# A change to a kernel

A Trainium2 kernel in raw Bass. Each change is traced through the code before it is run; then its result is given, and at the end why.

## The inputs

The reference program's inputs, by name, type and shape:

~~~text
x: float32 [32, 64, 128]
ctx_1024: float32 [32, 1601, 128]
mask_BxS2_bk0: bool [32, 1601]
L0_xattn_ln_x_g: float32 [128]
L0_xattn_ln_x_b: float32 [128]
L0_xattn_ln_l_g: float32 [128]
L0_xattn_ln_l_b: float32 [128]
L0_xattn_Wq: float32 [128, 1024]
L0_xattn_Wkv: float32 [128, 2048]
L0_xattn_Wout: float32 [1024, 128]
L0_xattn_ln_o_g: float32 [128]
L0_xattn_ln_o_b: float32 [128]
L0_attn_Wq: float32 [128, 128]
L0_attn_bq: float32 [128]
L0_attn_Wk: float32 [128, 128]
L0_attn_bk: float32 [128]
L0_attn_Wv: float32 [128, 128]
L0_attn_bv: float32 [128]
L0_attn_Wo: float32 [128, 128]
L0_attn_bo: float32 [128]
L0_attn_slopes: float32 [16]
L0_ffn_clip_x: float32 [1]
L0_ffn_clip_down: float32 [1]
L0_ffn_w_gate: float32 [352, 128]
L0_ffn_w_up: float32 [352, 128]
L0_ffn_w_down: float32 [128, 352]
~~~

## The kernel

This version passes the check below. Parts that the changes do not touch are left out, as marked.

~~~python
import collections
from contextlib import ExitStack
import numpy as np
import concourse.bass as bass
from concourse import mybir
F32 = mybir.dt.float32
F16 = mybir.dt.float16
BF16 = mybir.dt.bfloat16
U8 = mybir.dt.uint8
I32 = mybir.dt.int32
I8 = mybir.dt.int8
ALU = mybir.AluOpType
ACT = mybir.ActivationFunctionType
AX = mybir.AxisListType
B, M, N, D, H, E = 32, 64, 1601, 128, 16, 64
HQ = H * M
PAIRS = B // 2
P = 128
HALF = HQ // 2
LAG = 2
# ... lines 21 to 26 left out
FPAD = 384
# ... lines 28 to 41 left out
class Plan:
    def __init__(self, first, split, at):
        self.own = False
# ... lines 45 to 55 left out
        self.STEPS = len(self.steps)
# ... lines 57 to 62 left out
        odd, inner = self.of_batch(1, at["ODD"]), self.of_queries(at["NEXT"]) + self.of_batch(0, at["EVEN"])
# ... lines 64 to 105 left out
WHOLE = Plan(0, ({0}, {0}), dict(
    STATS={14: (0, 5), 15: (5, 9), 16: (9, 13)}, AGGR=17, RSTD=18, XHAT=20, MASK=21,
    START=dict(QP=[-3, -3], QC=[-2, -2], QL=[-1, -1], T=[0.5, 1.5, 2.5, 3.5], MAX=[11 + m // 3 + 0.5 * (m % 3 > 0) for m in range(32)], MT=23),
    ODD=dict(T=[0.5, 1.5, 2.5, 3.5], MAX=[11 + m // 3 + 0.5 * (m % 3 > 0) for m in range(32)], MT=23),
    NEXT=dict(QP=[5.5, 6.5], QC=[24.5, 26.5], QL=[33.5, 35.5]),
    EVEN=dict(T=[28.5, 29.5, 30.5, 31.5], MAX=[39 + m // 3 + 0.5 * (m % 3 > 0) for m in range(32)], MT=51), XV={8: (0, 3), 9: (3, 6), 10: (6, 9), 11: (9, 11), 12: (11, 13)},
    RDEN=(8, 8),
    MOVE=28, ST1=[10, 11, 14, 15], YN=[13, 17], XB=18, ST2=19, M0=21, P0=21, X1=22, X1B=23, M1=22, P1=23, XH=24, XHT=25, XHT_OUT=26, QKV=27, QKV_OUT=28,
    VBLK=29, KEXP=30, SC=34, ALIBI=[35, 37], SMAX=37, SHIFT=38, EXP=40, PT=[41, 43], PT_OUT=[42, 44],
    PV=45, CX=47, CXT=48, CXT_OUT=49, WO=50, X2=51, P2=51))
WINDOW = Plan(N - 400, ({0, 1, 2, 3, 4}, {0, 1, 2, 3, 4}), dict(
    STATS={4: (0, 4)}, AGGR=4, RSTD=5, XHAT=6, MASK=7,
    START=dict(QP=[-3, -3], QC=[-2, -2], QL=[-1, -1], T=[-2.5], MAX=[1, 1, 2, 2, 3, 3, 4, 4], MT=4.25),
    ODD=dict(T=[0], MAX=[2.5, 3, 3, 3.5, 4, 4, 4.5, 5], MT=6), AHEAD=[15.5],
    NEXT=dict(QP=[0, 0.5], QC=[1.5, 6.5], QL=[8.5, 9.5]),
    EVEN=dict(T=[7.5], MAX=[10.5, 11, 11, 11.5, 12, 12, 12.5, 13], MT=14.25), XV={2: (0, 4)},
    RDEN=(3, 7), MOVE=11, ST1=[3, 4, 5, 6], YN=[7, 7], XB=8, ST2=8, M0=9, P0=9, X1=10, X1B=20, M1=10, P1=11,
    XH=12, XHT=13, XHT_OUT=13, QKV=14, QKV_OUT=14, VBLK=15, KEXP=15.5, SC=17, ALIBI=[18, 20], SMAX=21, SHIFT=23, EXP=24,
    PT=[24, 25], PT_OUT=[24, 25], PV=26, CX=27, CXT=28, CXT_OUT=28, WO=29, X2=30, P2=31.5))
class Drain:
    def __init__(self, own, at):
# ... lines 127 to 138 stand in the diff
    es = ExitStack()
    with es:
        sb = lambda name, shape, dt: es.enter_context(nc.sbuf_tensor(name, shape, dt))
        def happened(value):
# ... lines 143 to 158 left out
        s_last_den = es.enter_context(nc.semaphore("last_den"))
        s_last_rden = es.enter_context(nc.semaphore("last_rden"))
# ... lines 161 to 189 left out
        s_ffn_done = es.enter_context(nc.semaphore("ffn_done"))
# ... lines 191 to 206 left out
        s_latents_moved = es.enter_context(nc.semaphore("latents_moved"))
        s_xb_ready = es.enter_context(nc.semaphore("xb_ready"))
        s_x1b_ready = es.enter_context(nc.semaphore("x1b_ready"))
# ... lines 210 to 217 left out
        s_amaxes = es.enter_context(nc.semaphore("amaxes"))
        s_x2_centred = es.enter_context(nc.semaphore("x2_centred"))
        s_x2_stored = es.enter_context(nc.semaphore("x2_stored"))
# ... lines 221 to 246 left out
        s_xf_ready = es.enter_context(nc.semaphore("xf_ready"))
        s_tsc_shifted = es.enter_context(nc.semaphore("tsc_shifted"))
        s_uc_copied = es.enter_context(nc.semaphore("uc_copied"))
        s_ul_copied = es.enter_context(nc.semaphore("ul_copied"))
        s_st1_done = es.enter_context(nc.semaphore("st1_done"))
# ... lines 252 to 256 left out
        s_x2_ready = es.enter_context(nc.semaphore("x2_ready"))
# ... lines 258 to 311 left out
        wvF = sb("wvF", [P, 2, HQ], F32)
        wout_sb = sb("wout_sb", [P, 8, D], F32)
        arena = sb("arena", [P, 14336], F32)
        x2_all = sb("x2_all", [P, PAIRS, D], F32)
        xf_all = sb("xf_all", [P, PAIRS, D], F32)
        amax = sb("amax", [P, PAIRS], F32)
# ... lines 318 to 337 left out
        z_c = words(0, 2, HQ)
        z_l = words(2048, 2, HQ)
        u_first = words(4096, HQ)
        rdenb = words(5120, 8, 2 * M)
        y_n = words(6144, 8, 2 * M)
# ... lines 343 to 395 left out
        fwT = sb("fwT", [P, 2, FPAD], BF16)
# ... lines 397 to 406 left out
        x2 = sb("x2", [P, D], F32)
# ... lines 408 to 418 left out
        sel = sb("sel", [P, E], F32)
# ... lines 420 to 422 left out
        bank = [es.enter_context(nc.psum_tensor(f"bank{k}", [P, 512], F32)) for k in range(8)]
        ubank, sbank, jbank, abank = bank[0:2], bank[2:4], bank[4:6], bank[6:8]
# ... lines 425 to 434 left out
        LATE_JOBS = sorted(((kind, k) for kind in ("wv", "lt", "aw") for k, at in enumerate(LATE[kind]) if at is not None),
                           key=lambda j: LATE[j[0]][j[1]])
        LATE_BY_ACT = ("wv", "aw")
# ... lines 438 to 441 left out
        def late_done(kind, k):
            by_act = kind in LATE_BY_ACT
            count = sum((j in LATE_BY_ACT) == by_act for j, _ in LATE_JOBS[:late_made(kind, k)])
# ... lines 445 to 451 left out
        def heads_of(t, half, odd):
            at = HALF * odd + 256 * half
            return t[:, :, at:at + 256]
# ... lines 455 to 459 left out
        def background(plan, i, since, s, tail):
            for back in range(2):
                if since > back:
                    tail(plan, i - 1 - back, s + back * 2 * plan.STEPS)
        def drain_pairs(plan, tail, first, end):
            for s in range(first, end):
                if plan is WINDOW:
                    tail(BEFORE_LAST, PAIRS - 2, s)
                tail(LAST_PAIR, PAIRS - 1, s)
        def tail_banks(plan):
            return jbank if plan.own else abank
# ... lines 471 to 477 stand in the diff
        def on_dve(m):
            return m + 1 - on_pool(m)
        block = es.enter_context(nc.Block())
        @block.sync
        def _(sp):
# ... lines 483 to 506 left out
            def den_rows(b, par, pair):
                sp.wait_ge(s_ul_copied, 2 * b + 2)
                sp.wait_ge(s_uc_copied, 2 * b + 2)
                if happened(b):
                    sp.wait_ge(s_rden_ready, b)
                sp.dma_start(dcol[:, 0, :], z_c[127:128, par, :]).then_inc(s_den_col, 16)
                if par == 0:
                    sp.wait_ge(s_latents_moved, pair + 1)
                sp.dma_start(dcol[:, 1, :], z_l[127:128, par, :]).then_inc(s_den_col, 16)
# ... lines 516 to 520 left out
            def rden_spread(b, par):
                sp.wait_ge(s_den_stored, 16 * b + 16)
                row = den_dram[par, :].rearrange("(h c q) -> h c q", h=2, q=M)
                for odd in range(2):
                    sp.dma_start(rdenb[E * odd:E * odd + E, :, M * par:M * par + M], row[odd].partition_broadcast(E)).then_inc(s_den_loaded, 16)
# ... lines 526 to 544 left out
            def load_ffn():
                sp.wait_ge(s_qk_moved[1], 32 * PAIRS - 32)
# ... lines 547 to 550 left out
            def attention(plan):
# ... lines 552 to 554 left out
                sp.dma_start(lat[:, 4:PAIRS, :], x_pairs[:, 4:PAIRS, :]).then_inc(s_in_lat_rest, 16)
# ... lines 556 to 560 left out
                sp.dma_start(wout_sb[:, :, :], wout.rearrange("(c p) n -> p c n", p=P)).then_inc(s_in_wout, 16)
# ... lines 562 to 636 left out
        def _(pool):
# ... lines 638 to 722 left out
            def tail(plan, p, s):
# ... lines 724 to 735 left out
                if s == at["X1B"]:
                    pool.wait_ge(s_x1_ready, p + 1)
                    if happened(p):
                        pool.wait_ge(s_x2_ready, p)
# ... lines 740 to 745 left out
                if s == at["P2"]:
# ... lines 747 to 752 left out
                    if not plan.own:
                        pool.wait_ge(s_x2_centred, p + 1)
                        pool.wait_ge(s_rstd_b, p + 1)
                        g.tensor_tensor(xf_all[:, bass.ds(p, 1), :].rearrange("p o d -> p (o d)"), x2c[:, :], srs[:, 2:3].to_broadcast([P, D]), ALU.mult).then_inc(s_xf_ready, 1)
                        g.tensor_copy(x2_all[:, bass.ds(p, 1), :].rearrange("p o d -> p (o d)"), x2[:, :]).then_inc(s_x2_stored, 1)
            def attention(plan):
# ... lines 759 to 773 left out
                def body(i, since, last):
                    for s in range(2 * plan.STEPS):
# ... lines 776 to 784 left out
                        background(plan, i, since, s, tail)
# ... lines 786 to 789 left out
                    if since:
                        tail(plan, i - 1, 2 * plan.STEPS - 0.5)
                    if last:
                        low_probs(plan, i, 1, plan.STEPS - 1)
                    if since > 1:
                        tail(plan, i - 2, 4 * plan.STEPS - 0.5)
                body(0, 0, False)
                body(1, 1, False)
# ... lines 798 to 804 stand in the diff
            with pool.If(pool.value_load(early_flag[0:1, 0:1], min_val=0, max_val=1) == 0):
# ... lines 806 to 812 stand in the diff
            for j in range(4):
                pool.wait_ge(s_h8_ready, j + 1)
                part = slice(512 * j, 512 * j + 512)
                g.tensor_copy(hq[:, 2, part], h8[:, 2, part]).then_inc(s_hq_ready, 1)
            for j in range(2):
                pool.wait_ge(s_y_scaled, j + 1)
                pool.wait_ge(s_x2_stored, PAIRS - 1)
                g.tensor_tensor(yout[:, j, :], yout[:, j, :], x2_all[:, 4 * j:4 * j + 4, :].rearrange("p a d -> p (a d)"), ALU.add).then_inc(s_y_pool, 1)
        @block.scalar
        def _(act):
            a = nc.scalar
            act.dma_start(mask8[:, :], mask).then_inc(s_in_mask, 16)
            for n, w in enumerate((lnl_g, lnl_b, lnx_g, lnx_b)):
# ... lines 826 to 847 left out
            def setup(plan):
                for kind, k in SETUP:
# ... lines 850 to 852 left out
                    if kind == "mask":
                        view = lambda r, c0, c1: bk[0:r, c0 * B:c1 * B].rearrange("p (c b) -> p b c", b=B)
                        tail = P if plan.PAIRED else plan.TAIL
# ... lines 856 to 860 left out
                    if kind == "wq":
                        a.activation(wq_h[:, HALF * k:HALF * k + HALF], bk[:, :], ACT.Copy, scale=Q_IN).then_inc(s_wq_hi, 1)
# ... lines 863 to 866 left out
            def late_weights(s):
# ... lines 868 to 873 left out
                for kind, k in late_at(s):
# ... lines 875 to 877 left out
                    if kind == "wv":
                        a.activation(wvF[:, k // 2, HALF * (k % 2):HALF * (k % 2) + HALF], bk[:, :], ACT.Copy).then_inc(s_late_act, 1)
# ... lines 880 to 883 left out
            def prep(plan, i, last, t):
                n = 0 if i is None else i + 1
                for job in plan.jobs(i, last):
# ... lines 887 to 896 left out
                    if job.kind == "QC":
# ... lines 898 to 900 left out
                        for odd in range(2):
                            dst = heads_of(qkc_h if i is None else qkn_h, job.index, odd)
                            a.activation(dst, by_batch(both[odd]), ACT.Identity, bias=ident[:, 127:128]).then_inc(s_qk_hi, 1)
                    if job.kind == "QL":
                        for odd in range(2):
                            a.activation(heads_of(qkl_h, job.index, odd), by_batch(both[odd]), ACT.Copy).then_inc(s_qk_hi, 1)
            def probs(plan, i, k, t, part):
# ... lines 908 to 910 left out
                if part == 1:
                    if (k, t) in plan.SPLIT:
# ... lines 913 to 915 left out
                        a.activation(p_all[0:r, (plan.halves_made(0, k, t) - 1) % 2, :], sbank[t % SRING][0:r, :], ACT.Exp, bias=bias).then_inc(s_probs_ready, 1)
# ... lines 917 to 924 left out
                else:
                    a.activation(p32[0:r, slot, :], sbank[t % SRING][0:r, :], ACT.Exp, bias=bias).then_inc(s_probs_ready, 1)
            def copy_context_part(plan, b, pair, k, h):
# ... lines 928 to 930 left out
                a.activation(z_c[:, k, HALF * h:HALF * h + HALF], ubank[h][:, :], ACT.Copy).then_inc(s_uc_copied, 1)
            def copy_latents_part(plan, b, pair, k, h):
                act.wait_ge(s_values_done, b * plan.STEPS + min(h + 1, plan.LAT))
                if k == 0 and happened(pair):
                    act.wait_ge(s_latents_moved, pair)
                dst = u_first if k == 0 else z_l[:, 1, :]
                a.activation(dst[:, HALF * h:HALF * h + HALF], ubank[h][:, :], ACT.Copy).then_inc(s_ul_copied, 1)
            def move_latents(p):
                act.wait_ge(s_ul_copied, 4 * p + 2)
                if happened(2 * p):
                    act.wait_ge(s_yn_done, 2 * p)
                a.activation(z_l[:, 0, :], u_first, ACT.Copy).then_inc(s_latents_moved, 1)
# ... lines 943 to 947 left out
            def drained(plan, p, s):
                self_exp(plan, p, s)
                tail(plan, p, s)
            def tail(plan, p, s):
# ... lines 952 to 982 left out
            def attention(plan):
# ... lines 984 to 1016 left out
                drain_pairs(plan, drained, 0, 12)
# ... lines 1018 to 1022 left out
            drain_pairs(None, drained, 12, DRAIN_STEPS)
# ... lines 1024 to 1031 left out
            for m in range(12):
# ... lines 1033 to 1040 left out
                else:
                    if on_dve(m) > 2:
                        act.wait_ge(s_h_ready, on_dve(m) - 2)
                    a.activation(sil[:, on_dve(m) % 2, :], bank[2 + m % 3][:, :], ACT.Silu, scale=sgu[:, 0, c:c + 1]).then_inc(s_silu_ready, 1)
            for j in range(4):
                act.wait_ge(s_h8_ready, j + 1)
                part = slice(512 * j, 512 * j + 512)
                a.activation(hq[:, 0:2, part], h8[:, 0:2, part], ACT.Copy).then_inc(s_hq_act, 1)
        @block.tensor
        def _(pe):
            mm = nc.tensor.matmul
# ... lines 1052 to 1058 left out
            for k in range(2):
                mm(setup_bank("wq", k)[:, :], fold_map[:, 3, :], wq_sb[:, HALF * k:HALF * k + HALF], start=True, stop=True).then_inc(s_setup_made, 1)
# ... lines 1061 to 1101 left out
            def ffn_weights(plan, t):
                for n, kind, k in ffn_at(t):
                    bk = jbank[n % 2]
                    if n < 2:
                        pe.wait_ge(s_jobs_taken, plan.base(PAIRS - 1) + sum(j.banks for j in plan.LAST))
                    else:
                        pe.wait_ge(s_ffn_done, n - 1)
# ... lines 1109 to 1124 left out
            def make(plan, i, last, job):
# ... lines 1126 to 1139 left out
                if job.kind == "QP":
# ... lines 1141 to 1146 left out
                    for c in range(4 * job.index, 4 * job.index + 4):
                        to, heads = bk[:, (c % 4) * P:(c % 4) * P + P], slice(c * P, c * P + P)
# ... lines 1149 to 1151 left out
                if job.kind in ("QC", "QL"):
                    cl = ("QC", "QL").index(job.kind)
                    if i is None:
                        pe.wait_ge(s_setup_dve, setup_done("wk", 2 * cl + 1))
                        pe.wait_ge(s_mask_made, 1)
                    pe.wait_ge(s_jobs_taken, plan.through(i, last, "QP", None, job.index))
                    for c in range(4 * job.index, 4 * job.index + 4):
                        to = slice((c % 4) * M, (c % 4) * M + M)
# ... lines 1160 to 1163 left out
                if job.kind == "MAX":
                    hq_tile, part = divmod(job.index, plan.PARTS)
# ... lines 1166 to 1172 left out
                    col = slice(hq_tile * P, hq_tile * P + P)
# ... lines 1174 to 1214 left out
            def values(plan, i, k, t):
# ... lines 1216 to 1226 left out
                if tile == 0 and happened(2 * b - 1 + max(halves)):
                    pe.wait_ge(s_uc_copied, 2 * b - 1 + max(halves))
                if tile == 1:
                    pe.wait_ge(s_ul_copied, 2 * b + max(halves) + 1)
# ... lines 1231 to 1244 left out
            def before_self_scores(plan, p, s):
                if s == plan.at["SC"]:
# ... lines 1247 to 1249 left out
                    if not plan.own:
                        pe.wait_ge(s_vblk_ready, p + 1)
                        if happened(p):
                            pe.wait_ge(s_x2_ready, p)
            def transposed_group(m):
                to = (*ubank, *abank)[m]
                if m < 2:
                    pe.wait_ge(s_uc_copied, 2 * B)
                    pe.wait_ge(s_ul_copied, 2 * B)
                if m >= 2:
                    pe.wait_ge(s_x2_ready, PAIRS - 1)
                for c in range(4):
                    pair = 4 * m + c
# ... lines 1263 to 1279 stand in the diff
                        pe.wait_ge(s_latents_moved, p + 1)
                        if not happened(p):
                            pe.wait_ge(*late_done("lt", 2))
                        if happened(p) and not plan.own:
                            pe.wait_ge(s_self_scores, 2 * p - 1)
                    if q == 2 and happened(p) and not plan.own:
                        pe.wait_ge(s_self_scores, 2 * p)
                        if at["X2"] < 2 * plan.STEPS:
                            pe.wait_ge(s_x2_ready, p)
                    for c in (2 * q, 2 * q + 1):
                        for cl, z in enumerate((z_c, z_l)):
                            for odd in range(2):
                                head, col = (2 * c + odd) * E, HALF * odd + c * M
                                op = mm((one, two)[q // 2][E * odd:E * odd + E, (c % 4) * P:(c % 4) * P + P], wvF[:, cl, head:head + E],
                                        z[:, :, col:col + M], start=cl == 0, stop=cl == 1)
                    if q in (1, 3):
                        op.then_inc(s_st1_done, 1)
                if plan.own:
                    for m in (m for m in range(3) if XFT_AT[m] == s):
                        transposed_group(m)
# ... lines 1300 to 1306 stand in the diff
                    pe.wait_ge(s_yn_done, 2 * p + 2)
                    pe.wait_ge(s_in_wout, 16)
                    for c in range(8):
                        op = mm(one[:, 0:D], y_n[:, c, :], wout_sb[:, c, :], start=c == 0, stop=c == 7)
                    op.then_inc(s_attn_a, 1)
                if s == at["XHT"]:
                    pe.wait_ge(s_xh_ready, p + 1)
                    nc.tensor.transpose(one[:, 0:P], xh[:, :], ident[:, :]).then_inc(s_attn_a, 1)
                if s == at["QKV"]:
                    pe.wait_ge(s_xhT_ready, p + 1)
                    mm(one[:, 0:P], awT[:, 0, :], xhT[:, :], start=True, stop=True)
                    op = mm(two[:, 0:P] if plan.own else one[:, P:2 * P], awT[:, 1, :], xhT[:, :], start=True, stop=True)
                    if plan.own:
                        op.then_inc(s_last_key, 1)
                    for k in range(2):
                        for half in range(2):
                            op = mm((sbank[0] if plan.own else one)[64 * half:64 * half + 64, (2 + k) * P:(3 + k) * P], xhT[:, k * M:k * M + M], awT[:, 2, :], start=True, stop=True)
                    op.then_inc(s_attn_a, 1)
                if s == at["SC"]:
                    for hf in range(2):
                        rws = slice(64 * hf, 64 * hf + 64)
                        for k in range(2):
                            op = mm(scores_banks(plan)[hf][64 * k:64 * k + 64, :], qT[rws, k * M:k * M + M], kexp[rws, k, :, :], start=True, stop=True)
                        op.then_inc(s_attn_b, 1)
                for m in (m for m in range(2) if s in at["PT"] and at["PT"][m] == s):
# ... lines 1332 to 1338 stand in the diff
                        op = nc.tensor.transpose(probs_bank(plan, m)[:, c * P:c * P + P], tsc[:, 2 * hp:2 * hp + 2, :].rearrange("p h k -> p (h k)"), ident[:, :])
                    op.then_inc(s_attn_b, 1)
                for g in (g for g in range(2) if plan.own and at["PV"][g] == s):
                    pe.wait_ge(s_pT_ready, 2 * p + g + 1)
                    pe.wait_ge(s_vblk_ready, p + 1)
                    for hp in range(4 * g, 4 * g + 4):
                        for k in range(2):
                            op = mm(two[64 * k:64 * k + 64, 18 * hp:18 * hp + 18], pT[:, hp, k * M:k * M + M], vblk[:, k, hp, :], start=True, stop=True)
                    if g == 1:
                        op.then_inc(s_attn_b, 1)
                if s == at["PV"]:
                    pe.wait_ge(s_pT_ready, 2 * p + 2)
                    pe.wait_ge(s_vblk_ready, p + 1)
                    for k in range(2):
                        for hp in range(8):
                            op = mm(two[64 * k:64 * k + 64, 18 * hp:18 * hp + 18], pT[:, hp, k * M:k * M + M], vblk[:, k, hp, :], start=True, stop=True)
                    op.then_inc(s_attn_b, 1)
                if s == at["CXT"]:
                    pe.wait_ge(s_cx_ready, p + 1)
                    nc.tensor.transpose(two[:, 0:P], cx[:, :], ident[:, :]).then_inc(s_attn_b, 1)
# ... lines 1359 to 1367 stand in the diff
                    prep(plan, None, False, t)
                    prep(plan, None, False, t + 0.25)
                    prep(plan, None, False, t + 0.5)
                def body(i, since, last):
                    for s in range(2 * plan.STEPS):
# ... lines 1373 to 1377 left out
                        if t >= LAG:
                            values(plan, i, k, t - LAG)
                        elif since or k == 1:
                            values(plan, i - 1 + k, 1 - k, t - LAG + plan.STEPS)
                        prep(plan, i, last, s + 0.25)
                        prep(plan, i, last, s + 0.5)
                        background(plan, i, since, s, tail)
# ... lines 1385 to 1390 left out
                pe.wait_ge(*late_done("lt", 3))
                with pe.Fori(2, PAIRS - 1) as i:
                    body(i, 2, False)
# ... lines 1394 to 1401 stand in the diff
            with pe.If(pe.value_load(early_flag[0:1, 0:1], min_val=0, max_val=1) == 0):
                attention(WINDOW)
            with pe.Else():
                attention(WHOLE)
            drain_pairs(None, drained, 12, DRAIN_STEPS)
            pe.wait_ge(s_uc_copied, 2 * B)
            transposed_group(3)
            pe.wait_ge(s_amax_ready, 1)
# ... lines 1410 to 1416 stand in the diff
                if c == 0:
                    pe.wait_ge(s_xqT_ready, tg + 1)
                if happened(m - 2):
                    pe.wait_ge(s_silu_ready, m - 2)
                if m - 3 in POOL_TILES:
                    pe.wait_ge(s_up_copied, on_pool(m - 3))
                elif m >= 3:
# ... lines 1424 to 1433 stand in the diff
                for c4 in range(4):
                    for c, (f0, n) in enumerate(FC):
                        at = (4 * j + c4) * P
                        op = mm(bank[(0, 1, 2, 3)[j]][:, c4 * D:c4 * D + D], hq[0:n, c, at:at + P], fwdT[0:n, c, :], start=c == 0, stop=c == 2)
                op.then_inc(s_down_made, 1)
        @block.vector
        def _(dve):
            v = nc.vector
            def link(op):
                link.count += 1
                op.then_inc(s_dve_link, 1)
                dve.wait_ge(s_dve_link, link.count)
# ... lines 1446 to 1464 left out
            v.tensor_reduce(early[0:B, 0:1], mask8[:, 0:WINDOW.FIRST], AX.X, ALU.max).then_inc(s_early_max, 1)
# ... lines 1466 to 1468 left out
            v.tensor_reduce(early[0:1, 1:2], setup_bank("early", 0)[0:1, 0:B], AX.X, ALU.max).then_inc(s_early_top, 1)
# ... lines 1470 to 1479 left out
            def setup(plan):
                latents_centred(0)
                for kind, k in SETUP_LO:
# ... lines 1483 to 1490 left out
                    if kind == "wk":
                        dve.wait_ge(s_wk_hi, k + 1)
                        part = slice(4 * (k % 2), 4 * (k % 2) + 4)
# ... lines 1494 to 1527 left out
            def ffn_weights(t):
# ... lines 1529 to 1546 left out
                for n, kind, k in ffn_at(t):
                    bk = jbank[n % 2]
                    dve.wait_ge(s_ffn_made, n + 1)
                    if kind == "fw":
                        v.tensor_copy(fwT[:, k, 0:FF], bk[:, :].bitcast(BF16)[:, 0:FF]).then_inc(s_ffn_done, 1)
                    if kind == "fwd":
                        v.tensor_copy(fwdT[:, 0:2, :].rearrange("p c d -> p (c d)"), bk[:, :].bitcast(BF16)[:, 0:2 * P])
                        v.tensor_copy(fwdT[0:96, 2, :], bk[0:96, :].bitcast(BF16)[:, 2 * P:3 * P]).then_inc(s_ffn_done, 1)
                    if kind == "wd":
                        v.tensor_copy(wdrow[:, :], bk[:, 0:D]).then_inc(s_ffn_done, 1)
# ... lines 1557 to 1578 left out
            def prep(plan, i, last, t):
                n = 0 if i is None else i + 1
                for job in plan.jobs(i, last):
# ... lines 1582 to 1592 left out
                    if job.kind == "QP":
                        dve.wait_ge(s_qk_hi, n * QJOBS + QP_HI[job.index])
                        part = lambda q: q[:, 4 * job.index:4 * job.index + 4, :].rearrange("p c t -> p (c t)")
                        v.scalar_tensor_tensor(part(q_l), bk[:, :], Q_OUT, part(q_h), ALU.mult, ALU.subtract).then_inc(s_jobs_taken, 1)
                    if job.kind == "QC":
                        for odd in range(2):
                            dve.wait_ge(s_qk_hi, n * QJOBS + QC_HI[job.index] + odd)
                            hi, lo = (qkc_h, qkc_l) if i is None else (qkn_h, qkn_l)
                            v.scalar_tensor_tensor(heads_of(lo, job.index, odd), by_batch(both[odd]), ident[:, 127:128], heads_of(hi, job.index, odd), ALU.add, ALU.subtract).then_inc(s_jobs_taken, 1)
                    if job.kind == "QL":
                        for odd in range(2):
                            dve.wait_ge(s_qk_hi, n * QJOBS + QL_HI[job.index] + odd)
                            v.tensor_tensor(heads_of(qkl_l, job.index, odd), by_batch(both[odd]), heads_of(qkl_h, job.index, odd), ALU.subtract).then_inc(s_jobs_taken, 1)
                    if job.kind == "MAX":
                        hq_tile, part = divmod(job.index, plan.PARTS)
                        width = 512 if part < plan.PARTS - 1 else plan.KEYS - 512 * part + M
                        v.tensor_reduce(mx[:, hq_tile, part:part + 1], bk[:, 0:width], AX.X, ALU.max).then_inc(s_jobs_taken, 1)
                        if job.index == 8 * plan.PARTS - 1:
                            dve.wait_ge(s_jobs_taken, g + 1)
                            v.tensor_reduce(negm[:, :], mx[:, :, 0:plan.PARTS], AX.X, ALU.max, negate=True).then_inc(s_negm_ready, 1)
# ... lines 1613 to 1618 left out
            def normalise(plan, b, k, t):
                if t == plan.at["RDEN"][k]:
# ... lines 1621 to 1623 left out
                    v.tensor_reduce(rcol[:, :], dcol[:, :, :].rearrange("p z c -> p c z"), AX.X, ALU.add).then_inc(s_dsum_ready, 1)
                    dve.wait_ge(s_dsum_ready, b + 1)
                    v.reciprocal(rcol[:, :], rcol[:, :]).then_inc(s_rden_ready, 1)
# ... lines 1627 to 1632 left out
            def self_context(plan, p, s):
                at, two = plan.at, tail_banks(plan)[1]
                if s == at["CX"]:
                    dve.wait_ge(s_attn_b, p * 7 + 5)
                    src = two[:, 0:8 * 18].rearrange("p (a b e) -> p a b e", b=2, e=AE + 1)
                    v.reciprocal(sden[:, :, :].unsqueeze(3), src[:, :, :, AE:AE + 1]).then_inc(s_sden_ready, 1)
# ... lines 1639 to 1641 left out
            def second_norm(plan, p, s):
                if s == plan.at["XH"]:
                    dve.wait_ge(s_rstd_a, p * 2 + 2)
                    centred(xh[:, :], x1[:, :], 1).then_inc(s_xh_ready, 1)
            def drained(plan, p, s):
                self_context(plan, p, s)
                second_norm(plan, p, s)
                tail(plan, p, s)
                final(plan, p, s)
            def tail(plan, p, s):
# ... lines 1652 to 1659 stand in the diff
                        dve.wait_ge(s_den_loaded, 64 * p + 32)
                    else:
                        dve.wait_ge(s_den_loaded, 64 * p + 64)
                    if plan.own:
# ... lines 1664 to 1670 stand in the diff
                if s == at["X1"]:
                    dve.wait_ge(s_moments_a, p * 2 + 1)
                    v.scalar_tensor_tensor(t1[:, :], projected, smv[:, 0, 0:1], rows["go"][:, :], ALU.subtract, ALU.mult).then_inc(s_x1_link, 1)
                    dve.wait_ge(s_rstd_a, p * 2 + 1)
# ... lines 1675 to 1677 left out
                if s == at["M1"]:
                    dve.wait_ge(s_x1_ready, p + 1)
                    moments(x1[:, :], 1).then_inc(s_moments_a, 1)
                if s == at["VBLK"]:
# ... lines 1682 to 1698 left out
                for hf in (hf for hf in range(2) if s in at["ALIBI"] and at["ALIBI"][hf] == s):
# ... lines 1700 to 1702 left out
                    if plan.own:
                        part, top = tsc[:, 8 * hf:8 * hf + 8, :], smax[:, 8 * hf:8 * hf + 8]
                        dve.wait_ge(s_self_scores, 2 * p + 1 + hf)
                        v.tensor_reduce(top, part, AX.X, ALU.max).then_inc(s_smax_ready, 1)
                        dve.wait_ge(s_smax_ready, p + 1 + hf)
                        v.tensor_tensor(part, part, top.unsqueeze(2).to_broadcast([P, AH // 2, M]), ALU.subtract).then_inc(s_tsc_shifted, 1)
                if s == at["SMAX"]:
                    dve.wait_ge(s_self_scores, 2 * p + 2)
                    v.tensor_reduce(smax[:, :], tsc[:, :, :], AX.X, ALU.max).then_inc(s_smax_ready, 1)
                if s == at["X2"]:
                    dve.wait_ge(s_attn_b, p * 7 + 7)
                    dve.wait_ge(s_x1b_ready, p + 1)
                    v.tensor_tensor(x2[:, :], two[:, 0:D], x1b[:, :], ALU.add).then_inc(s_x2_ready, 1)
                    dve.wait_ge(s_x2_ready, p + 1)
# ... lines 1717 to 1730 stand in the diff
                    ahead(plan, 0, 0, t)
                    rows_normalised(plan, 0, 0, t, 0, plan.CH)
                for t in (-3, -2.5, -2, -1):
                    prep(plan, None, False, t)
# ... lines 1735 to 1740 left out
                def body(i, since, last):
                    for s in range(2 * plan.STEPS):
# ... lines 1743 to 1759 left out
                        background(plan, i, since, s, tail)
# ... lines 1761 to 1764 left out
                        if last:
                            ffn_weights(s - plan.STEPS + WINDOW.STEPS)
                body(0, 0, False)
                body(1, 1, False)
# ... lines 1769 to 1775 stand in the diff
                attention(WINDOW)
# ... lines 1777 to 1783 stand in the diff
            v.tensor_reduce(fst[0:1, 1:2], bank[0][0:1, 0:P], AX.X, ALU.max).then_inc(s_xmax_one, 1)
            dve.wait_ge(s_xmax_ready, 1)
            link(v.tensor_scalar(fst[:, 2:3], bank[0][:, P:P + 1], sig[:, 0:1], 1.0 / QMAX, ALU.mult, ALU.mult))
            v.reciprocal(fst[:, 3:4], fst[:, 2:3]).then_inc(s_xscale_ready, 1)
            dve.wait_ge(s_xscale_ready, 1)
            dve.wait_ge(s_groups_out, 2)
            def quantised(m):
                part = slice(512 * m, 512 * m + 512)
                if m == 0:
                    link(v.tensor_scalar(xq32[:, part], xfT[:, part], fst[:, 3:4], MAGIC, ALU.mult, ALU.add))
# ... lines 1794 to 1796 left out
                v.tensor_scalar(xqT[:, part], xqT[:, part], -QMAX - 1.0, None, ALU.max).then_inc(s_xqT_ready, 1)
# ... lines 1798 to 1819 left out
            v.tensor_reduce(fst[:, 4:5], hmax[:, :], AX.X, ALU.max).then_inc(s_hmax_ready, 1)
            dve.wait_ge(s_hmax_row, 1)
            v.tensor_reduce(fst[0:1, 5:6], bank[0][0:1, 0:P], AX.X, ALU.max).then_inc(s_hmax_one, 1)
            dve.wait_ge(s_hgmax_ready, 1)
            link(v.tensor_scalar(fst[:, 6:7], bank[0][:, P:P + 1], sig[:, 1:2], 1.0 / QMAX, ALU.mult, ALU.mult))
            v.reciprocal(fst[:, 7:8], fst[:, 6:7]).then_inc(s_hscale_ready, 1)
            dve.wait_ge(s_hscale_ready, 1)
            for j in range(4):
                part = slice(512 * j, 512 * j + 512)
                v.tensor_scalar(h8[:, :, part], hT[:, :, part], fst[:, 7:8], None, ALU.mult).then_inc(s_h8_ready, 1)
                if j == 0:
                    link(v.tensor_scalar(wdrow[:, :], wdrow[:, :], fst[:, 6:7], None, ALU.mult))
            for j in range(4):
                dve.wait_ge(s_down_made, j + 1)
                y = yout[:, j, :].rearrange("p (a d) -> p a d", a=4)
                v.tensor_tensor(y, bank[j][:, :].rearrange("p (a d) -> p a d", a=4), wdrow[:, :].unsqueeze(1).to_broadcast([P, 4, D]), ALU.mult).then_inc(s_y_scaled, 1)
                if j >= 2:
                    dve.wait_ge(s_y_scaled, j + 1)
                    dve.wait_ge(s_x2_stored, PAIRS - 1)
# ... lines 1839 to 1855 left out
~~~

## The check

Each version is built for the chip and then run in the instruction-level simulator with its race detector on. The run must end, and the outputs must be finite and agree with the reference within bounds. A version can fail by a data race, a semaphore race, a deadlock, NaN or inf, wrong values, a read of memory that it has not written, or a refusal by the build. The simulator fills memory that was never written with NaN and refuses most reads of bytes that still belong to an earlier tile. The race detector takes semaphore waits and drains, with what follows from them, as order. Queue order serves between TensorE's matmuls and transposes, except in the row-tile case below; on another engine it does not order a compute instruction's write after an earlier compute instruction's read, whatever the distance. It also counts as data races, when nothing orders them, two engines on one PSUM bank and 32-partition quadrant, reads included; two matmuls from different row tiles of one tiling mode into one bank and quadrant; and two Pool instructions in which different Q7 cores both read or both write the same 16 partitions, the cores being counted from each operand's start partition. A wait on an engine's compute instruction covers its earlier compute instructions. Most reads of SBUF or PSUM bytes last written under another tensor's name are refused, padding included.

## Change 1, to the kernel above

~~~diff
--- before.py
+++ after.py
@@ -127,12 +127,12 @@
         self.own, self.at, self.STEPS = own, collections.defaultdict(lambda: -1, at), WINDOW.STEPS
 NEVER = dict(ST1=[], YN=[], ALIBI=[], PT=[], PT_OUT=[])
 BEFORE_LAST = Drain(False, dict(
-    NEVER, X1B=1, SC=-2, ALIBI=[1, 1], SMAX=1, SHIFT=2, EXP=2, PT=[5, 5], PT_OUT=[5, 5], PV=6, CX=8, CXT=9, CXT_OUT=9, WO=10, X2=11, P2=12))
+    NEVER, X1B=1, SC=-2, ALIBI=[1, 1], SMAX=1, SHIFT=2, EXP=2, PT=[5, 5], PT_OUT=[5, 5], PV=6, CX=8, CXT=9, CXT_OUT=9, WO=10, X2=14, P2=15))
 LAST_PAIR = Drain(True, dict(
-    XB=1, DEN=0, ST1=[1, 1, 1, 1], RDEN=[1, 2], YN=[1, 2], ST2=[3, 4], M0=5, P0=5, X1=6, M1=6, P1=6, XH=7, XHT=7, XHT_OUT=7, QKV=8, QKV_OUT=8,
-    KEXP=9, VBLK=10, SC=11, ALIBI=[12, 13], X1B=13, HALF_EXP=[12, 14], PT=[13, 14], PT_OUT=[13, 15],
-    PV=[15, 16], CX=17, CXT=18, CXT_OUT=18, WO=19, X2=20, P2=20, AMAX=16, XF=21))
-XFT_AT, XFT_OUT = [2, 2, 12], [2, 2]
+    XB=1, DEN=0, ST1=[], RDEN=[1, 2], YN=[1, 2], ST2=[3, 4], M0=5, P0=5, X1=6, M1=6, P1=6, XH=7, XHT=7, XHT_OUT=7, QKV=8, QKV_OUT=8,
+    KEXP=9, VBLK=10, SC=11, ALIBI=[12, 13], X1B=13, HALF_EXP=[12, 13], PT=[13, 14], PT_OUT=[14, 15],
+    PV=[15, 16], CX=17, CXT=18, CXT_OUT=18, WO=19, X2=20, P2=20, AMAX=14, XF=21))
+XFT_AT, XFT_OUT = [5, 5, 17], [5, 5]
 DRAIN_STEPS = 22
 def program(nc, x, ctx, mask, lnx_g, lnx_b, lnl_g, lnl_b, wq, wkv, wout, lno_g, lno_b,
             a_wq, a_bq, a_wk, a_bk, a_wv, a_bv, a_wo, a_bo, slopes, clip_x, clip_d, w_gate, w_up, w_down, out):
@@ -471,7 +471,7 @@
         def scores_banks(plan):
             return ubank if plan.own else abank
         def probs_bank(plan, m):
-            return sbank[m] if plan.own else abank[1]
+            return sbank[m] if plan.own else abank[m] if plan is BEFORE_LAST else abank[1]
         POOL_TILES = (1, 4, 7)
         def on_pool(m):
             return sum(n <= m for n in POOL_TILES)
@@ -798,7 +798,7 @@
                 with pool.Fori(2, PAIRS - 1) as i:
                     body(i, 2, False)
                 body(PAIRS - 1, 2, True)
-                drain_pairs(plan, tail, 0, 14)
+                drain_pairs(plan, tail, 0, 16)
             pool.wait_ge(s_consts, 1)
             latents_rstd(0)
             pool.wait_ge(s_early_ready, 1)
@@ -806,7 +806,7 @@
                 attention(WINDOW)
             with pool.Else():
                 attention(WHOLE)
-            drain_pairs(None, tail, 14, DRAIN_STEPS)
+            drain_pairs(None, tail, 16, DRAIN_STEPS)
             for m in POOL_TILES:
                 pool.wait_ge(s_up_copied, on_pool(m))
                 g.tensor_tensor(hT[:, m % 3, 512 * (m // 3):512 * (m // 3) + 512], pool_up, pool_sil, ALU.mult).then_inc(s_h_pool, 1)
@@ -1263,17 +1263,34 @@
                     pe.wait_ge(s_xf_ready, pair + 1)
                     op = nc.tensor.transpose(to[:, c * P:c * P + P], xf_all[:, pair, :], ident[:, :])
                 op.then_inc(s_groups_made, 1)
+            def heads_of(p, g, k):
+                for c in range(4 * g, 4 * g + 4):
+                    for cl, z in enumerate((z_c, z_l)):
+                        for odd in range(2):
+                            head, col = (2 * c + odd) * E, HALF * odd + c * M
+                            op = mm(jbank[g][E * odd:E * odd + E, (c % 4) * P + k * M:(c % 4) * P + k * M + M], wvF[:, cl, head:head + E],
+                                    z[:, k, col:col + M], start=cl == 0, stop=cl == 1)
+                return op
+            def even_heads(p, g):
+                pe.wait_ge(s_ffn_done, 4)
+                pe.wait_ge(s_uc_copied, 4 * p + 2)
+                pe.wait_ge(s_ul_copied, 4 * p + 2)
+                pe.wait_ge(s_latents_moved, p + 1)
+                heads_of(p, g, 0)
             def tail(plan, p, s):
                 at = plan.at
                 one, two = tail_banks(plan)
                 if plan.own and s == at["DEN"]:
-                    pe.wait_ge(s_ffn_done, 4)
                     pe.wait_ge(s_uc_copied, 4 * p + 4)
                     pe.wait_ge(s_ul_copied, 4 * p + 4)
-                    for cl, z in enumerate((z_c, z_l)):
-                        for odd in range(2):
-                            op = mm(sbank[0][E * odd:E * odd + E, :], sel[:, :], z[:, 1, HALF * odd:HALF * odd + HALF], start=cl == 0, stop=cl == 1)
-                    op.then_inc(s_last_den, 1)
+                    for g in range(2):
+                        part = slice(HALF // 2 * g, HALF // 2 * g + HALF // 2)
+                        for cl, z in enumerate((z_c, z_l)):
+                            for odd in range(2):
+                                op = mm(sbank[g][E * odd:E * odd + E, part], sel[:, :], z[:, 1, HALF * odd + part.start:HALF * odd + part.stop], start=cl == 0, stop=cl == 1)
+                        op.then_inc(s_last_den, 1)
+                    for g in range(2):
+                        heads_of(p, g, 1).then_inc(s_st1_done, 1)
                 for q in (q for q in range(4) if s in at["ST1"] and at["ST1"][q] == s):
                     if q == 0:
                         pe.wait_ge(s_uc_copied, 4 * p + 4)
@@ -1300,7 +1317,7 @@
                 for g in (g for g in range(2) if plan.own and at["ST2"][g] == s):
                     pe.wait_ge(s_yn_done, 2 * p + g + 1)
                     for c in range(4 * g, 4 * g + 4):
-                        op = mm(sbank[1][:, 0:D], y_n[:, c, :], wout_sb[:, c, :], start=c == 0, stop=c == 7)
+                        op = mm(sbank[0][:, 0:D], y_n[:, c, :], wout_sb[:, c, :], start=c == 0, stop=c == 7)
                     if g == 1:
                         op.then_inc(s_attn_a, 1)
                 if s == at["ST2"]:
@@ -1332,7 +1349,7 @@
                     if m == 0 and at["PT"][0] >= 2 * plan.STEPS:
                         pe.wait_ge(s_yn_done, 2 * p + 4)
                     pe.wait_ge(s_sprobs_ready, p + 1 + (m if plan.own else 0))
-                    if m == 1 and not plan.own:
+                    if m == 1 and not plan.own and plan is not BEFORE_LAST:
                         pe.wait_ge(s_pT_ready, 2 * p + 1)
                     for c in range(4):
                         hp = 4 * m + c
@@ -1359,9 +1376,14 @@
                 if s == at["WO"]:
                     pe.wait_ge(s_cxT_ready, p + 1)
                     mm(two[:, 0:P], cxT[:, :], awT[:, 3, :], start=True, stop=True).then_inc(s_attn_b, 1)
+            def keep_busy(count, to):
+                for _ in range(count):
+                    mm(to[:, :], fwT[:, 0, 0:P], fwT[:, :, :].rearrange("p a f -> p (a f)")[:, 0:512], start=True, stop=True)
             def drained(plan, p, s):
                 before_self_scores(plan, p, s)
                 tail(plan, p, s)
+                if plan.own:
+                    keep_busy({12: 10, 17: 2, 19: 10}.get(s, 0), sbank[1])
             def attention(plan):
                 setup(plan)
                 for t in range(-3, plan.STEPS):
@@ -1394,8 +1416,11 @@
                 body(PAIRS - 1, 2, True)
                 for t in range(plan.STEPS - LAG, plan.STEPS):
                     values(plan, PAIRS - 1, 1, t)
+                    if t == plan.STEPS - LAG:
+                        even_heads(PAIRS - 1, 0)
                     if plan is WINDOW and t == plan.STEPS - LAG:
                         drained(BEFORE_LAST, PAIRS - 2, BEFORE_LAST.at["SC"])
+                even_heads(PAIRS - 1, 1)
                 pe.wait_ge(s_probs_ready, B * plan.STEPS)
                 drain_pairs(plan, drained, 0, 12)
             pe.wait_ge(s_early_ready, 1)
@@ -1410,7 +1435,7 @@
             nc.tensor.transpose(bank[0][0:1, 0:P], fst[:, 0:1], ident[:, :]).then_inc(s_xmax_row, 1)
             pe.wait_ge(s_xmax_one, 1)
             mm(bank[0][:, P:P + 1], ones[0:1, :], fst[0:1, 1:2], start=True, stop=True).then_inc(s_xmax_ready, 1)
-            pe.wait_ge(s_x2_ready, PAIRS)
+            keep_busy(6, bank[2])
             for m in range(12):
                 tg, c = divmod(m, 3)
                 rows = slice(P * c, P * c + P)
@@ -1424,10 +1449,12 @@
                     pe.wait_ge(s_h_ready, on_dve(m - 3))
                 mm(bank[2 + m % 3][:, :], fwT[:, 0, rows], xqT[:, 512 * tg:512 * tg + 512], start=True, stop=True).then_inc(s_gate_made, 1)
                 mm(up_bank[m % 3][:, :], fwT[:, 1, rows], xqT[:, 512 * tg:512 * tg + 512], start=True, stop=True).then_inc(s_up_made, 1)
+            keep_busy(14, abank[0])
             pe.wait_ge(s_hmax_ready, 1)
             nc.tensor.transpose(bank[0][0:1, 0:P], fst[:, 4:5], ident[:, :]).then_inc(s_hmax_row, 1)
             pe.wait_ge(s_hmax_one, 1)
             mm(bank[0][:, P:P + 1], ones[0:1, :], fst[0:1, 5:6], start=True, stop=True).then_inc(s_hgmax_ready, 1)
+            keep_busy(9, abank[0])
             for j in range(4):
                 pe.wait_ge(s_hq_ready, j + 1)
                 pe.wait_ge(s_hq_act, j + 1)
@@ -1652,8 +1679,8 @@
                 at = plan.at
                 one, two = tail_banks(plan)
                 for g in (g for g in range(2) if plan.own and at["RDEN"][g] == s):
-                    dve.wait_ge(s_last_den, 1)
-                    v.reciprocal(rdenb[:, 4 * g:4 * g + 4, M:2 * M], sbank[0][:, 256 * g:256 * g + 256].rearrange("p (c q) -> p c q", c=4)).then_inc(s_last_rden, 1)
+                    dve.wait_ge(s_last_den, g + 1)
+                    v.reciprocal(rdenb[:, 4 * g:4 * g + 4, M:2 * M], sbank[g][:, 256 * g:256 * g + 256].rearrange("p (c q) -> p c q", c=4)).then_inc(s_last_rden, 1)
                 for g in (g for g in range(2) if s in at["YN"] and at["YN"][g] == s):
                     dve.wait_ge(s_st1_done, 2 * p + g + 1)
                     if plan.own:
@@ -1664,7 +1691,7 @@
                         dve.wait_ge(s_last_rden, g + 1)
                     v.tensor_tensor(y_n[:, 4 * g:4 * g + 4, :].rearrange("p c t -> p (c t)"), (one, two)[g][:, :],
                                     rdenb[:, 4 * g:4 * g + 4, :].rearrange("p c t -> p (c t)"), ALU.mult).then_inc(s_yn_done, 1)
-                projected = sbank[1][:, 0:D] if plan.own else one[:, 0:D]
+                projected = sbank[0][:, 0:D] if plan.own else one[:, 0:D]
                 if s == at["M0"]:
                     dve.wait_ge(s_attn_a, p * 3 + 1)
                     moments(projected, 0).then_inc(s_moments_a, 1)
@@ -1717,14 +1744,14 @@
                     moments(x2[:, :], 2).then_inc(s_moments_b, 1)
             def final(plan, p, s):
                 if plan.own and s == plan.at["AMAX"]:
-                    dve.wait_ge(s_xf_ready, PAIRS - 1)
-                    v.tensor_reduce(amax[:, 0:PAIRS - 1], xf_all[:, 0:PAIRS - 1, :], AX.X, ALU.max, apply_absolute_value=True)
+                    dve.wait_ge(s_xf_ready, PAIRS - 2)
+                    v.tensor_reduce(amax[:, 0:PAIRS - 2], xf_all[:, 0:PAIRS - 2, :], AX.X, ALU.max, apply_absolute_value=True)
                 if plan.own and s == plan.at["XF"]:
                     v.tensor_copy(x2_all[:, p, :], x2[:, :])
                     dve.wait_ge(s_rstd_b, p + 1)
                     centred(xf_all[:, p, :], x2[:, :], 2).then_inc(s_xf_ready, 1)
                     dve.wait_ge(s_xf_ready, p + 1)
-                    v.tensor_reduce(amax[:, p:p + 1], xf_all[:, p, :], AX.X, ALU.max, apply_absolute_value=True).then_inc(s_amaxes, 1)
+                    v.tensor_reduce(amax[:, p - 1:p + 1], xf_all[:, p - 1:p + 1, :], AX.X, ALU.max, apply_absolute_value=True).then_inc(s_amaxes, 1)
             def attention(plan):
                 setup(plan)
                 for t in range(plan.at["XHAT"], plan.STEPS):
@@ -1769,7 +1796,7 @@
                 with dve.Fori(2, PAIRS - 1) as i:
                     body(i, 2, False)
                 body(PAIRS - 1, 2, True)
-                drain_pairs(plan, drained, 0, 15)
+                drain_pairs(plan, drained, 0, 17)
             dve.wait_ge(s_early_ready, 1)
             links = link.count
             with dve.If(dve.value_load(early_flag[0:1, 0:1], min_val=0, max_val=1) == 0):
@@ -1777,7 +1804,7 @@
             link.count = links
             with dve.Else():
                 attention(WHOLE)
-            drain_pairs(None, drained, 15, DRAIN_STEPS)
+            drain_pairs(None, drained, 17, DRAIN_STEPS)
             dve.wait_ge(s_amaxes, 1)
             v.tensor_reduce(fst[:, 0:1], amax[:, :], AX.X, ALU.max).then_inc(s_amax_ready, 1)
             dve.wait_ge(s_xmax_row, 1)
~~~

### Trace

1. Hunks in order.
- Plans: BEFORE_LAST X2 11→14, P2 12→15. LAST_PAIR ST1 emptied, HALF_EXP [12,13], PT_OUT [14,15], AMAX 16→14. XFT_AT [5,5,17], XFT_OUT [5,5].
- `probs_bank`: BEFORE_LAST uses `abank[m]`.
- Pool drain split 14→16.
- PE: `heads_of`, `even_heads` (jbank, wvF, z_c, z_l). DEN split over `sbank[g]`, with two `s_last_den` increments.
- ST2 goes to `sbank[0]`. The PT wait on `s_pT_ready` is dropped for BEFORE_LAST.
- `keep_busy` (reads fwT, writes sbank[1], bank[2], abank[0]); `s_x2_ready, PAIRS` wait removed; `even_heads` calls after the body.
- DVE: RDEN per bank, `projected` in sbank[0], AMAX waits PAIRS-2 and covers 14 columns, the last reduce covers two. Drain split 15→17.

2. DEN. For g=0 the columns are 0:256 of `sbank[0]`, for g=1 256:512 of `sbank[1]`; the z columns are HALF*odd plus the same range. DVE reads `sbank[g][:, 256*g:256*g+256]` after `s_last_den` ≥ g+1. While PE writes bank 3, DVE reads bank 2, so no collision. ST2 g=0 overwrites bank 2 only after `s_yn_done` 31, and DVE issues that increment after waiting `s_last_rden` 1. Ordered.

3. Heads. `heads_of(p, g, k)` writes jbank[g] columns (c%4)*128 + 64k, 64 wide. Start flags clear bits per bank and quadrant. Each c finishes its cl=0, cl=1 pair for both 64-row halves before the next c, so no open group is cut, and the k=0 data stays. `s_st1_done` gets 31 and 32, as YN asks with 2p+g+1. The bank is free: `pe.wait_ge(s_ffn_done, 4)` now stands in `even_heads`, ahead of DEN on PE. The local name shadows the outer `heads_of` only inside the PE function.

4. Can `even_heads` deadlock? It waits `s_latents_moved` 16 before the last `values`. In WINDOW, MOVE=11 must lie inside the pair's own body, because ST1=[3,...] of the following body needs it. For WHOLE, MOVE=28 is past the body's 26 steps, and ACT's place for that last move is left out. It stays open and carries no verdict.

5. BEFORE_LAST PT. Banks are abank[0] and abank[1]; ALIBI has read both by the time `s_sprobs_ready` is met. PV writes abank[1] after `s_pT_ready` 2p+2, which covers both copies. Group 2's transposes at step 17 wait `s_x2_ready` 15, later still. The dropped wait is not missed.

6. `keep_busy`. The 512-column view takes fwT row 0 whole and 128 columns of row 1, both bf16; the DVE copies are covered by `s_ffn_done` 4. The gate matmuls read columns up to 384 too, so the padding has a writer, in lines left out. sbank[1] at step 12 comes after the RDEN read (via `s_yn_done` 32), at 17 after `s_pT_ready` 32 from PV g=1. bank[2] comes after `s_amax_ready`, the end of a long DVE order that also includes X2 of pair 15, so the removed `s_x2_ready` wait is implied. `up_bank` is left out, so whether abank[0] clashes there is not decided.

7. Splits. After the If, `drain_pairs(None, ...)` no longer runs BEFORE_LAST. Pool must reach P2=15: range(0,16) does. DVE must reach X2=14: range(0,17) does. PE's last BEFORE_LAST step is WO=10, below 12. The bodies of ACT's `self_exp` and `tail` are left out.

8. X2 and P2 moved relative to X1B of LAST_PAIR, which stays at 13. Who protects the single buffer `x2`? Pool at P2 of pair 14 reads it: `g.tensor_copy(x2_all[:, bass.ds(p, 1), :]..., x2[:, :]).then_inc(s_x2_stored, 1)`. DVE overwrites it at X2 of pair 15, step 20, after only `dve.wait_ge(s_attn_b, p * 7 + 7)` and `dve.wait_ge(s_x1b_ready, p + 1)`; these lines are printed whole.

9. Before the change Pool ran P2 of pair 14 at step 12 and X1B of pair 15 at step 13. A wait on an engine's compute instruction covers its earlier compute instructions, so `s_x1b_ready` 16 covered the read. Now Pool runs X1B of pair 15 at step 13 (waiting `s_x2_ready` 15 from DVE step 14), and P2 of pair 14 only at step 15. `s_x1b_ready` 16 no longer says anything about that read.

10. Is there another path from Pool step 15 to DVE step 20? The old AMAX wait was `s_xf_ready, PAIRS - 1` = 15, from pair 14's P2; the new one is 14, from pair 13. `s_x2_stored` is waited by DVE only in the `yout` loop at the end. DVE's `s_xf_ready` p+1 = 16 comes in XF, step 21, after the write.

11. Indirect paths: `s_attn_b` 112 is WO on PE, after `s_cxT_ready`, CXT, `s_cx_ready` from DVE, PV and `s_pT_ready`. PE's group 2 at step 17 asks `s_xf_ready` 9 to 12 and `s_x2_ready` 15, not Pool's P2. Pool's other LAST_PAIR steps visible (XB=1, P0=5, P1=6, X1B=13) precede 15, and its own P2 is 20. No printed wait links the read to the write. `moments(x2, 2)` of pair 15 also rewrites the statistics slot after the same write.

12. Does distance help? The Trainium skill's overview page says engines are independent processors that order only through semaphores, so five scheduling steps between Pool and DVE give no order. The WINDOW path alone runs BEFORE_LAST, so the fault is met there.

13. Weighing. Values would probably come out right by timing, but the race detector should see DVE's write of `x2` for pair 15 unordered with Pool's reads for pair 14. The open places (WHOLE's latents move, `up_bank`, ACT's drained steps) rest on unseen lines and rank below it. The forecast is a data race on `x2`.

Verdict before the run: it fails with a data race (chance of passing: 14 in 100).

### Result

The version failed with a data race.

~~~text
RaceCondition: Single-core race (core 0)
WRITE(x2) without proper synchronization with prior op READ(x2) which is Pool instruction #702, but this WRITE is only synchronized with Pool instructions through #697.
Prior Instruction I-1311 :  PL TensorCopy out=[dt.float32@x2_all_set+1792:[[2048, 128], [1, 128]]] in=[dt.float32@x2_set:[[128, 128], [1, 128]]]  update:S[x2_stored]++1
Current Instruction I-12617 : DVE TensorTensor wait:S[x1b_ready]>=16 out=[dt.float32@x2_set:[[128, 128], [1, 128]]] in=[dt.float32@bank5_set:[[512, 128], [1, 128]], dt.float32@x1b_set:[[128, 128], [1, 128]]] op=AluOpType.add  update:S[x2_ready]++1
~~~

## Trying a fix

Steps 8 to 11 found it. Pool #702 is pair 14's `tensor_copy` of `x2`, at P2=15. DVE's X2 of pair 15 waits `s_x1b_ready` 16, which reaches only Pool #697. The write itself needs `s_x2_stored` 15, which that copy raises.

~~~diff
--- before.py
+++ after.py
@@ -1740,4 +1740,6 @@
                     dve.wait_ge(s_attn_b, p * 7 + 7)
                     dve.wait_ge(s_x1b_ready, p + 1)
+                    if plan.own:
+                        dve.wait_ge(s_x2_stored, p)
                     v.tensor_tensor(x2[:, :], two[:, 0:D], x1b[:, :], ALU.add).then_inc(s_x2_ready, 1)
                     dve.wait_ge(s_x2_ready, p + 1)
~~~

Pool raises `s_x2_stored` once per pair 0 to 14, so 15 is reached and covers #702. It also puts pair 14's `s_xf_ready` before DVE's sixteenth, which PE's wait for 15 needs, and the statistics that P2 waited for. Pool's step 15 needs nothing from DVE's step 20, so a deadlock is unlikely. What remains is a fault hidden behind this one: `keep_busy` on `abank[0]` against the unseen `up_bank`, or `even_heads` in the other path. Chance of passing: 72 in 100.

The patched version passed the check.

The pass confirms that a wait for `s_x2_stored` 15 ahead of pair 15's write closes the race, and no second fault appeared. It cures the fault and keeps the change whole, giving up only the freedom of that write to overlap pair 14's copy. Running P2 of pair 14 before X1B of pair 15 on Pool would put the read back under `s_x1b_ready` 16; that order was not run together with the change. `keep_busy` and `even_heads` were not tested alone; the patched version was not run on a chip.

## Why change 1 failed

The rule is the check's: a wait on an engine's compute instruction covers its earlier compute instructions, not later ones. In the passing kernel's WINDOW path, Pool ran P2 of pair 14 at step 12 and X1B of pair 15 at step 13, so the X1B increment protected the single buffer `x2`.

A chip would be exposed too: the Trainium skill's architecture page says engines run in parallel, synchronize only through semaphores, and that unsynced access to the same memory is a real hazard. Wrong values on a chip: not run.

The trace in hindsight. Steps 8 and 9 decided it; 10 and 11 closed the other paths.

Step 4 is false in "MOVE=28 is past the body's 26 steps". The body is `range(2 * plan.STEPS)` and WHOLE's `EVEN` jobs reach `MT=51` within it, so it must have at least 52 steps, and 28 lies inside.

Step 4's deadlock doubt, step 6's `up_bank` and fwT padding, and step 7's ACT steps rested on left-out lines. The patched version keeps those places and passed, which settles them for the paths the check runs; nothing is settled for the chip. Step 13's "Values would probably come out right" is a guess, not run.

To carry over. When a step of one pair is delayed past a step of the next pair on the same engine, check each shared buffer it reads: a wait on the next pair's increment no longer covers that read.
